# A change to a kernel

A Trainium2 kernel in Tile. Each change is traced through the code before it is run; then its result is given, and at the end why.

## The inputs

From the reference program:

~~~python
kernel_name = 'mk_recurrent_d2_jaxref_r8_3048f7'
~~~

The reference program's inputs, by name, type and shape:

~~~text
L0_attn_x: float32 [16, 512, 128]
L0_attn_w_in: float32 [256, 128]
L0_attn_b_in: float32 [256]
L0_attn_w_a: float32 [128, 1, 32]
L0_attn_b_a: float32 [128]
L0_attn_w_b: float32 [128, 1, 32]
L0_attn_b_b: float32 [128]
L0_attn_w_out: float32 [128, 256]
L0_attn_b_out: float32 [128]
L0_ffn_wqkv: float32 [2, 128, 1536]
L0_ffn_q_scale: float32 [2, 64]
L0_ffn_k_scale: float32 [2, 64]
L0_ffn_wo: float32 [2, 512, 128]
L0_ffn_ln_g: float32 [2, 128]
L0_ffn_ln_b: float32 [2, 128]
L0_ffn_w1: float32 [2, 128, 682]
L0_ffn_b1: float32 [2, 682]
L0_ffn_w2: float32 [2, 341, 128]
L0_ffn_b2: float32 [2, 128]
L1_attn_Wq: float32 [128, 128]
L1_attn_bq: float32 [128]
L1_attn_Wk: float32 [128, 128]
L1_attn_bk: float32 [128]
L1_attn_Wv: float32 [128, 128]
L1_attn_bv: float32 [128]
L1_attn_Wo: float32 [128, 128]
L1_attn_bo: float32 [128]
L1_ffn_gamma_x: float32 [128]
L1_ffn_gamma_slot: float32 [128]
L1_ffn_slot_embeds: float32 [8, 64, 128]
L1_ffn_w1: float32 [128, 512]
L1_ffn_w2: float32 [512, 128]
~~~

## The kernel

This version passes the check below. Parts that the changes do not touch are left out, as marked.

~~~python
from contextlib import ExitStack
import numpy as np
import concourse.bass as bass
import concourse.tile as tile
from concourse import mybir
from concourse.masks import make_identity
F32 = mybir.dt.float32
F32R = mybir.dt.float32r
AF = mybir.ActivationFunctionType
ALU = mybir.AluOpType
AX = mybir.AxisListType
PSUM = bass.MemoryType.PSUM
DRAM = bass.MemoryType.DRAM
T = 512
D = 128
NW = 6
WS = 96
HID = 341
CH = [(0, 128), (128, 128), (256, 85)]
BIG = 1.0e30
ISQ8 = 1.0 / float(np.sqrt(8.0))
SQ128 = float(np.sqrt(128.0))
NBUF = {
    "s0": 2, "q0": 4, "B0": 2, "hT0": 2, "wq0": 2, "rt0": 2, "kT0": 2, "qT0": 2, "y0": 2, "lg0": 1, "wc0": 1, "o0": 1, "pt0": 1, "xi0": 3,
    "sa": 4, "qka": 2, "QSc": 3, "KSc": 3, "mmc": 1,
    "sd": 5, "ond": 1,
    "sb": 2, "Db": 1, "gmb": 2, "xrb": 2, "xTb": 1, "slb": 1, "prb": 1,
}
NPSUM = {"pq": 1, "sc": 1, "x": 1, "y": 1, "a": 1, "s1": 1, "s2": 1, "pv": 1}
TAGS = {"pq0": "pq", "pq1": "pq", "sc0": "sc", "sc1": "sc", "tr0": "x", "tr1": "y", "aA": "a", "aS1": "a", "aS2": "a", "aM": "a", "s1": "s1", "s2": "s2", "pv": "pv"}
TAIL = {
    ("aA", 2): ["tr0"], ("aA", 1): ["tr0"], ("aM", 2): ["tr1"], ("aM", 1): ["tr1"],
    ("s1", 1): ["s1", "pq0"], ("s2", 1): ["s2", "sc0"], ("s2", 2): ["s2", "sc0"],
}
TLS = True
CONV = 1.8
CONV0 = -0.2
TOT = {"C": 204.0, "P": 11.0, "L0": 93.0, "A": 24.0, "S1": 57.0, "S2": 52.6, "M": 33.0}
PLAN = [['L0', 0.0, 0.98], ['L0b', 1.4137, 0.98], ['A', 2.6025, 0.5], ['S1', 3.27875, 0.9696], ['S2', 3.8427842671143075, 0.98], ['M', 3.2785282551938075, 0.95]]
def tables():
# ... lines 41 to 46 left out
    power = (t - f(T // 2)) / f(32.0)
    sc = base[None, :] ** power[:, None]
    cos, sin = np.cos(fr), np.sin(fr)
    rot = np.stack(
        [
            np.concatenate([cos * sc, cos * sc], 1),
            np.concatenate([-sin * sc, sin * sc], 1),
            np.concatenate([cos / sc, cos / sc], 1),
            np.concatenate([-sin / sc, sin / sc], 1),
        ]
    ).astype(f)
# ... lines 58 to 77 left out
    for p in range(2):
        mask[:64, p] = m0 if p == 0 else m
        mask[64:, p] = m
    rot = np.ascontiguousarray(rot.reshape(4, 4, 128, 64).transpose(2, 0, 1, 3)).reshape(128, 1024)
    return rot, rope, mask.reshape(128, 256), col
def bc_row(ap, parts):
    return ap.rearrange("(o d) -> o d", o=1).to_broadcast([parts, ap.shape[0]])
def body(ctx, tc, a):
    nc = tc.nc
    NB = a["x"].shape[0]
    V, S, G, PE = nc.vector, nc.scalar, nc.gpsimd, nc.tensor
    dma = nc.sync.dma_start
    bcp = NW * NB
    const = ctx.enter_context(tc.tile_pool(name="const", bufs=1))
    dram = ctx.enter_context(tc.tile_pool(name="dram", bufs=1, space=DRAM))
    psb = ctx.enter_context(tc.tile_pool(name="psB", bufs=1, space=PSUM))
    def pst(par, nm):
        g = TAGS[("s1", "s2", "aA", "pv")[par]]
        return psb.tile([128, 512], F32, tag=g, name=nm, bufs=NPSUM[g])
    s0d = dram.tile([NB, T, D], F32, name="s0d")
    xnd = dram.tile([NB, 128, 512], F32, name="xnd")
    xnTd = dram.tile([NB, 128, 512], F32, name="xnTd")
    part = dram.tile([WS // 4, bcp, 512], F32, name="part")
    ident = const.tile([128, 128], F32, name="ident")
    make_identity(nc, ident)
    mhalf = const.tile([128, 16], F32, name="mhalf")
    G.memset(mhalf, -0.5)
    def layer_stats(pool, src, par, nm):
        st = pool.tile([128, 4, 6], F32, tag=f"st{par}", name=f"st{nm}")
        mv = pool.tile([128, 4, 2], F32, tag=f"mv{par}", name=f"mv{nm}")
        for p in range(4):
            V.bn_stats(st[:, p, :], src[:, p, :])
            V.bn_aggr(mv[:, p, :], st[:, p, :])
        ve = pool.tile([128, 4], F32, tag=f"ve{par}", name=f"ve{nm}")
        V.tensor_scalar(ve, mv[:, :, 1], 1e-5, None, ALU.add)
        rs = pool.tile([128, 4], F32, tag=f"rs{par}", name=f"rs{nm}")
        G.tensor_tensor(rs, ve, mhalf[:, 0:4], ALU.pow)
        return mv, rs
    def normalise(dst, src, mv, rs):
        for p in range(4):
            V.tensor_scalar(dst[:, p, :], src[:, p, :], mv[:, p, 0:1], rs[:, p : p + 1], ALU.subtract, ALU.mult)
    def transpose4(dst, src, par, nm, eng):
        pt = pst(par, nm)
        for p in range(4):
            PE.transpose(pt[:, p * 128 : p * 128 + 128], src(p), ident)
        eng(dst, pt)
    wo = const.tile([128, 2, 4, 128], F32, name="wo")
    w1h = const.tile([128, 2, 2 * HID], F32R, name="w1h")
    w1l = const.tile([128, 2, 2 * HID], F32R, name="w1l")
    w2 = const.tile([128, 2, 3, 128], F32, name="w2")
    b1 = const.tile([128, 2, 2, 3], F32, name="b1")
    rot = const.tile([128, 2, 2, 4, 2, 64], F32, name="rot")
    maskf = const.tile([128, 2, 128], F32, name="maskf")
    wqd = dram.tile([2, 4, 128, 2, 384], F32R, name="wqd")
    wk0 = ctx.enter_context(tc.tile_pool(name="wk0", bufs=2))
    hbuf, vbuf = [], []
    for l in range(2):
        t = wk0.tile([128, 4, 128], F32, name=f"hbuf{l}", bufs=1)
# ... lines 136 to 138 left out
        for i in range(2):
            v = wk0.tile([128, 4, 2, 65], F32, name=f"vbuf{l}{i}", bufs=1)
            vs = wk0.tile([128, 4, 2, 65], F32, name=f"vsbuf{l}{i}", bufs=1)
            for t in (v, vs):
                G.memset(t[:, :, :, 64:65], 1.0)
            G.memset(vs[0:64, 0], 0.0)
            vb.append((v, vs))
        vbuf.append(vb)
    qks, Vts = {}, []
    mxd = dram.tile([2, 4, 2, 2048], F32R, name="mxd")
    scq = dram.tile([2, 512, 512], F32R, name="scq")
    sck = dram.tile([2, 512, 2, 512], F32R, name="sck")
    x1d = dram.tile([4, T, D], F32, name="x1d")
    pools = {"0": wk0}
    cnt = [0, 0]
    def mk(sid, b, dflt):
        def tl(shape, tag, dt=F32):
            cnt[0] += 1
            tg = f"{tag}{sid}"
            return pools[sid].tile(shape, dt, tag=tg, name=f"{tag}{sid}_{b}_{cnt[0]}", bufs=NBUF.get(tg, 2))
        def pt_(nm, tag=dflt):
            cnt[0] += 1
            alt = TAIL.get((tag, NB - b))
            if alt:
                tag = alt[cnt[1] % len(alt)]
                cnt[1] += 1
            return psb.tile([128, 512], F32, tag=TAGS[tag], name=f"{nm}{sid}_{b}_{cnt[0]}", bufs=NPSUM[TAGS[tag]])
        def quad(src, nm, tag=dflt):
            pt = pt_(nm, tag)
            for p in range(4):
                PE.transpose(pt[:, p * 128 : p * 128 + 128], src(p), ident)
            return pt
        def split(pt, tag):
            t = tl([128, 2, 512], tag, F32R)
            S.copy(t[:, 0, :], pt)
            V.tensor_tensor(t[:, 1, :], pt, t[:, 0, :].bitcast(F32), ALU.subtract)
            return t
        return tl, pt_, quad, split
    def mm3(out, lh, ll, rh, rl, start=True, stop=True):
        PE.matmul(out, lh, rh, start=start, stop=False)
        PE.matmul(out, lh, rl, start=False, stop=False)
        PE.matmul(out, ll, rh, start=False, stop=stop)
    def setup():
        tl, pt_, quad, split = mk("0", 0, "tr0")
        lg = tl([128, 4], "lg")
        dma(out=lg, in_=a["lgb"])
        dma(out=b1.rearrange("p l k j -> p (l k j)"), in_=a["b1p"])
        wcol = tl([128, 1], "wc")
        dma(out=wcol, in_=a["wcol"])
        dma(out=maskf.rearrange("p i k -> p (i k)"), in_=a["mask"])
        qkb = tl([128, 2, 2, 64], "q")
        dma(out=qkb.rearrange("p l i d -> p (l i d)"), in_=bc_row(a["qks"], 128))
        V.tensor_scalar(qkb[:, :, 0, :], qkb[:, :, 0, :], 8.0, None, ALU.mult)
        rt = tl([128, 4, 4, 64], "rt")
        dma(out=rt.rearrange("p i n d -> p (i n d)"), in_=a["rot"])
        yield 1
        for l in range(2):
            for i in range(4):
                sc = qkb[:, l, i // 2, :]
                if i % 2:
                    for k in range(2):
                        V.tensor_tensor(
                            rot[:, l, 1, :, i // 2, 32 * k : 32 * k + 32], rt[:, i, :, 32 * k : 32 * k + 32],
                            sc[:, None, 32 - 32 * k : 64 - 32 * k].to_broadcast([128, 4, 32]), ALU.mult,
                        )
                else:
                    V.tensor_tensor(rot[:, l, 0, :, i // 2, :], rt[:, i], sc[:, None, :].to_broadcast([128, 4, 64]), ALU.mult)
            for c in range(4):
                w = tl([128, 384], "s")
                dma(out=w, in_=a["wqkv"][l, :, 384 * c : 384 * c + 384])
                wt = tl([128, 2, 384], "wq", F32R)
                V.tensor_copy(wt[:, 0, :], w)
                V.tensor_tensor(wt[:, 1, :], w, wt[:, 0, :].bitcast(F32), ALU.subtract)
                dma(out=wqd[l, c].bitcast(F32), in_=wt.bitcast(F32))
                yield 1
            dma(out=wo[:, l], in_=a["wo"][l].rearrange("(c p) d -> p c d", p=128))
            w1 = tl([128, 2 * HID], "rt")
            dma(out=w1, in_=a["w1"][l])
            dma(out=w2[:, l].rearrange("p j d -> p (j d)"), in_=a["w2p"][l])
            V.tensor_scalar(w2[:, l, 2, :], w2[:, l, 2, :], wcol, None, ALU.mult)
            for k in range(2):
                for j, (r, n) in enumerate(CH):
                    pb = pt_("pb")
                    PE.matmul(pb[:n, 0:1], w1[:, k * HID + r : k * HID + r + n], lg[:, 2 * l + 1 : 2 * l + 2], start=True, stop=True)
                    V.tensor_tensor(b1[:n, l, k, j : j + 1], b1[:n, l, k, j : j + 1], pb[:n, 0:1], ALU.add)
            V.tensor_scalar(w1, w1, lg[:, 2 * l : 2 * l + 1], None, ALU.mult)
            V.tensor_copy(w1h[:, l, :], w1)
            V.tensor_tensor(w1l[:, l, :], w1, w1h[:, l, :].bitcast(F32), ALU.subtract)
            yield 1
    def load_x(tl, b, tag):
        x = tl([128, 4, 128], tag)
        dma(out=x, in_=a["x"][b].rearrange("(n p) d -> p n d", p=128))
        return x
    def layer(b, l, box):
        tl, pt_, quad, split = mk("0", b, f"tr{l}")
        if l == 0:
            xf = tl([128, 4, 128], "xi")
            dma(out=xf, in_=xnd[b].rearrange("t (p d) -> t p d", p=4))
            box[b] = xf
        xf = box[b]
        def shift(src):
            h = hbuf[l]
            dma(out=h[:, :, 0:64], in_=src[:, :, 0:64])
            dma(out=h[1:128, :, 64:128], in_=src[0:127, :, 64:128])
            dma(out=h[0:1, 1:4, 64:128], in_=src[127:128, 0:3, 64:128])
            return h
        yield 1
        if l == 0:
# ... lines 247 to 249 left out
            dma(out=hs[64:128, 1:512], in_=xnTd[b, 64:128, 0:511])
        else:
            hs = pt_("hT")
            PE.matmul(hs[64:128, 0:1], ident[0:64, 64:128], ident[0:64, 0:1], start=True, stop=True)
            for p in range(4):
                n = 128 if p < 3 else 127
                PE.transpose(hs[0:64, p * 128 : p * 128 + 128], xf[:, p, 0:64], ident)
                PE.matmul(hs[64:128, p * 128 + 1 : p * 128 + 1 + n], xf[:n, p, 64:128], ident[:n, :n], start=True, stop=True)
        hT = split(hs, "hT")
        oT = tl([128, 4, 512], "B")
        yield 2
        def proj(c):
# ... lines 262 to 264 left out
            rt = tl([128, 4, 4, 64], "rt")
            v, vs = vbuf[l][c % 2]
            for p2 in range(0, 4, 2):
                qk = tl([128, 2, 256], "q")
                for i in range(2):
                    p = p2 + i
                    pq = pt_("pq", f"pq{l}")
                    cs = slice(p * 128, p * 128 + 128)
                    mm3(pq[:, 0:384], hT[:, 0, cs], hT[:, 1, cs], wq[:, 0, :], wq[:, 1, :])
                    S.copy(qk[:, i, :], pq[:, 0:256])
                    S.copy(v[:, p, :, 0:64], pq[:, 256:384].rearrange("t (h d) -> t h d", h=2))
                    yield 1.3
                ps = slice(p2, p2 + 2)
                V.tensor_tensor(
                    rt[:, ps].rearrange("t p (i h) d -> t p i h d", i=2), qk.rearrange("t p (i h d) -> t p i h d", i=2, h=2),
                    rot[:, l, 0, ps, :, None, :].to_broadcast([128, 2, 2, 2, 64]), ALU.mult,
                )
                t2 = tl([128, 2, 2, 2, 2, 32], "q")
                V.tensor_tensor(
                    t2, qk.rearrange("t p (i h s d) -> t p i h s d", i=2, h=2, s=2)[:, :, :, :, ::-1, :],
                    rot[:, l, 1, ps].rearrange("t p i (s d) -> t p i s d", s=2)[:, :, :, None, :, :].to_broadcast([128, 2, 2, 2, 2, 32]), ALU.mult,
                )
                sq = tl([128, 8, 64], "q")
                S.activation(sq, qk.rearrange("t p (g d) -> t (p g) d", d=64), AF.Square)
                V.tensor_reduce(ss[:, ps, :].rearrange("t p g -> t (p g)"), sq, AX.X, ALU.add)
                rf = rt[:, ps].rearrange("t p g d -> t (p g d)")
                G.tensor_tensor(rf, rf, t2.rearrange("t p i h s d -> t (p i h s d)"), ALU.add)
            dma(out=vs[0:64, 1:4], in_=v[64:128, 0:3])
            dma(out=vs[64:128], in_=v[0:64])
# ... lines 294 to 300 left out
        def turn(c):
            rt, v, vs = pj.pop(c)
            qT = tl([128, 512], "qT")
            S.copy(qT, quad(lambda p: rt[:, p, 0:2, :].rearrange("t g d -> t (g d)"), "qT"))
            yield 1
            kT = tl([128, 512], "kT")
            S.copy(kT, quad(lambda p: rt[:, p, 2:4, :].rearrange("t g d -> t (g d)"), "kT"))
            yield 1
            pj[c] = (qT, kT, v, vs)
        def attend(c):
            qT, kT, v, vs = pj.pop(c)
            o = tl([128, 4, 2, 64], "o")
            for hh in range(2):
                r0 = 64 * hh
                sc = pt_("sc", f"sc{l}")
                s4 = sc.rearrange("t (p k) -> t p k", p=4)
                for u in range(8):
                    q0 = 64 * (u % 2)
                    k0 = 64 * max(u - 1, 0)
                    PE.matmul(
                        s4[q0 : q0 + 64, u // 2, :],
                        qT[r0 : r0 + 64, 64 * u : 64 * u + 64],
                        kT[r0 : r0 + 64, k0 : k0 + 128] if u else kT[r0 : r0 + 64, None, 0:64].to_broadcast([64, 2, 64]),
                        start=True, stop=True,
                    )
                yield 1.2
                m = tl([128, 4], "m")
                pr = tl([128, 4, 128], "s")
                for p in range(4):
                    V.tensor_tensor_reduce(pr[:, p, :], s4[:, p, :], maskf[:, min(p, 1), :], -1.0, BIG, ALU.add, ALU.min, m[:, p : p + 1])
                for p in range(4):
                    S.activation(pr[:, p, :], pr[:, p, :], AF.Exp, bias=m[:, p : p + 1], scale=-1.0)
                yield 1.5
                prT = tl([128, 512], "pt")
                S.copy(prT, quad(lambda p: pr[:, p, :], "prT"))
                yield 0.6
                po3 = pt_("po")[:, 0:260].rearrange("t (p d) -> t p d", p=4)
                for u in range(8):
                    PE.matmul(
                        po3[64 * (u % 2) : 64 * (u % 2) + 64, u // 2, :],
                        prT[:, 64 * u : 64 * u + 64],
                        (v if u % 2 else vs)[:, u // 2, hh, :],
                        start=True, stop=True,
                    )
                ri = tl([128, 4], "ri")
# ... lines 346 to 366 left out
        mv, rs = layer_stats(wk0, h, "_0", f"C{b}{l}")
        hn = tl([128, 4, 128], "s")
        normalise(hn, h, mv, rs)
        yield 3
        hnT = split(quad(lambda p: hn[:, p, :], "hnT"), "hT")
        hh = tl([128, 3, 512], "B")
        G.memset(hh[64:128, 2, :], 16.0)
        yield 2
        for j, (r, n) in enumerate(CH):
            pg = pt_("pg")
            cs = slice(HID + r, HID + r + n)
            mm3(pg[:n], w1h[:, l, cs], w1l[:, l, cs], hnT[:, 0, :], hnT[:, 1, :])
            V.tensor_scalar(hh[:n, j, :], pg[:n], b1[:n, l, 1, j : j + 1], None, ALU.add)
            yield 0.8
        S.activation(hh, hh, AF.Gelu)
        for j, (r, n) in enumerate(CH):
            pa = pt_("pa")
            cs = slice(r, r + n)
            mm3(pa[:n], w1h[:, l, cs], w1l[:, l, cs], hnT[:, 0, :], hnT[:, 1, :])
            V.scalar_tensor_tensor(hh[:n, j, :], pa[:n], b1[:n, l, 0, j : j + 1], hh[:n, j, :], ALU.add, ALU.mult)
            yield 0.8
        pw = pt_("pw2")
        for p in range(4):
            for j, (r, n) in enumerate(CH):
                n1 = 86 if j == 2 else n
                PE.matmul(pw[:, p * 128 : p * 128 + 128], hh[:n1, j, p * 128 : p * 128 + 128], w2[:n1, l, j, :], start=(j == 0), stop=(j == 2))
        V.tensor_tensor(xf, xf, pw.rearrange("t (p d) -> t p d", p=4), ALU.add)
        yield 3
    def pre(b):
        g0 = box.pop(b)
        tl, pt_, quad, split = mk("a", b, "aA")
        x = load_x(tl, b, "s")
        s0 = tl([128, 4, 128], "s")
        dma(out=s0, in_=s0d[b].rearrange("(n p) d -> p n d", p=128))
        th = tl([128, 4, 128], "s")
        S.activation(th, g0, AF.Tanh, scale=0.5)
        V.scalar_tensor_tensor(th, th, 1.0, g0, ALU.add, ALU.mult)
        G.tensor_tensor(th, th, s0, ALU.mult)
        x1 = tl([128, 4, 128], "s")
        V.scalar_tensor_tensor(x1, th, 0.5, x, ALU.mult, ALU.add)
        dma(out=x1d[b % 4].rearrange("(n p) d -> p n d", p=128), in_=x1)
        yield 3
        mv, rs = layer_stats(pools["a"], x1, "_a", f"D{b}")
        xn1 = tl([128, 4, 128], "s")
        normalise(xn1, x1, mv, rs)
        nn = tl([128, 4], "nn")
        V.tensor_tensor(nn, mv[:, :, 1], rs, ALU.mult)
        V.tensor_tensor(nn, nn, rs, ALU.mult)
        V.tensor_scalar(nn, nn, 128.0, 1e-24, ALU.mult, ALU.max)
        rr = tl([128, 4], "rr")
        G.tensor_tensor(rr, nn, mhalf[:, 0:4], ALU.pow)
        V.tensor_scalar(rr, rr, SQ128, None, ALU.mult)
        xr = mk("b", b, "aM")[0]([128, 4, 129], "xr")
        G.memset(xr[:, :, 128:129], 1.0)
        for p in range(4):
            V.tensor_scalar(xr[:, p, 0:128], xn1[:, p, :], rr[:, p : p + 1], None, ALU.mult)
        xrs[b] = xr
        yield 3
        xnT = tl([128, 512], "s")
        S.copy(xnT, quad(lambda p: xn1[:, p, :], "xnT"))
        yield 1
        qk = [tl([128, 4, 128], "qk") for _ in range(2)]
        Vt = Vts[b % 2]
        for p in range(4):
            py = pt_("py")
            PE.matmul(py[:, :384], xnT[:, p * 128 : p * 128 + 128], wl1, start=True, stop=True)
            yb = tl([128, 48, 4, 2], "s")
            V.tensor_tensor(yb.rearrange("t h i e -> t (h i e)"), py[:, :384], bl1, ALU.add)
            t1 = tl([128, 48, 2, 4], "s")
            t2 = tl([128, 48, 2, 4], "s")
            for k_, t in ((0, t1), (1, t2)):
                G.tensor_tensor(
                    t, yb[:, :, None, :, k_].to_broadcast([128, 48, 2, 4]),
                    rope[:, k_, p].rearrange("t (a i) -> t a i", a=2)[:, None, :, :].to_broadcast([128, 48, 2, 4]), ALU.mult,
                )
            t1f = t1.rearrange("t h a i -> t (h a i)")
            t2f = t2.rearrange("t h a i -> t (h a i)")
            for i in range(2):
                G.tensor_tensor(qk[i][:, p, :], t1f[:, 128 * i : 128 * i + 128], t2f[:, 128 * i : 128 * i + 128], ALU.add)
            G.tensor_tensor(
                Vt[:, p, 0:144].rearrange("t (h r) -> t h r", r=9)[:, :, 0:8], t1f[:, 256:384].rearrange("t (h i) -> t h i", i=8),
                t2f[:, 256:384].rearrange("t (h i) -> t h i", i=8), ALU.add,
            )
            yield 2
        sc_ = (
            scq[b % 2].rearrange("(a s j r) t -> s j a r t", a=8, s=2, j=4),
            sck[b % 2].rearrange("(a s j r) c t -> s j c a r t", a=8, s=2, j=4),
        )
        for i in range(2):
            pq = quad(lambda p: qk[i][:, p, :], "pqk")
            hi = tl([128, 512], "s", F32R)
            S.copy(hi, pq)
            lo = tl([128, 512], "s", F32R)
            V.tensor_tensor(lo, pq, hi.bitcast(F32), ALU.subtract)
            for j, t in enumerate((hi, lo, hi) if i else (hi, hi, lo)):
                for k_ in range(2):
                    dst = sc_[1][k_, j, k_] if i else sc_[0][k_, j]
                    dma(out=dst.bitcast(F32), in_=t[64 * k_ : 64 * k_ + 64].bitcast(F32))
            yield 3
    def first(b):
        tl, pt_, quad, split = mk("c", b, "aS1")
        for G_ in range(4):
            QS = tl([128, 512], "QS", F32R)
            KS = tl([128, 2, 512], "KS", F32R)
            for t, src in ((QS, scq), (KS, sck)):
                G.dma_start(out=t, in_=src[b % 2, 128 * G_ : 128 * G_ + 128])
            mx = tl([128, 4, 4], "mx")
            yield 2
            for qt in range(4):
                for g in range(4):
                    sc = pt_("s1", "s1")
                    r0 = 64 * (g // 2)
                    PE.matmul(sc, QS[r0 : r0 + 64, qt * 128 : qt * 128 + 128], KS[r0 : r0 + 64, g % 2, :], start=True, stop=True)
                    V.tensor_reduce(mx[:, g, qt : qt + 1], sc, AX.X, ALU.max)
                    yield 0.7
            pm = pt_("pm")
            PE.transpose(pm[:16, 0:128], mx.rearrange("t g q -> t (g q)"), ident)
            mm = tl([16, 2, 128], "mm", F32R)
            S.activation(mm[:, 0, :], pm[:16, 0:128], AF.Copy, scale=-1.0)
            V.scalar_tensor_tensor(mm[:, 1, :], pm[:16, 0:128], -1.0, mm[:, 0, :].bitcast(F32), ALU.mult, ALU.subtract)
            dst = mxd[b % 2, G_]
            dma(out=dst.rearrange("j (n t) -> n j t", t=128).bitcast(F32), in_=mm.bitcast(F32))
            for j in range(2):
                G.dma_start(out=QS.rearrange("(g r) t -> r g t", r=32)[24 + j], in_=dst[j].rearrange("(g t) -> g t", g=4))
            qks[b, G_] = (QS, KS)
            yield 1
    def second(b):
        tl, pt_, quad, split = mk("d", b, "aS2")
        on = tl([128, 4, 2, 4, 2, 8], "on")
        Vt = Vts[b % 2]
        for G_ in range(4):
            QS, KS = qks.pop((b, G_))
            pv = pt_("pv", "pv")
            for kt in range(4):
                es = []
                for g in range(4):
                    sc = pt_("s2", "s2")
                    r0 = 64 * (g // 2)
                    PE.matmul(sc, KS[r0 : r0 + 64, g % 2, kt * 128 : kt * 128 + 128], QS[r0 : r0 + 64, :], start=True, stop=True)
                    e = tl([128, 512], "s")
                    S.activation(e, sc, AF.Exp, scale=ISQ8)
                    es.append(e)
                    yield 0.6
                for g in range(4):
                    hd = 8 * (g % 2) + 2 * G_ + g // 2
                    q = 2 * (g % 2) + g // 2
                    PE.matmul(
                        pv[32 * q : 32 * q + 32, :], Vt[:, kt, 9 * hd : 9 * hd + 32], es[g],
                        start=(kt == 0), stop=(kt == 3),
                    )
            ou = tl([128, 512], "s")
            S.copy(ou, pv)
            yield 0.5
            pu4 = quad(lambda p: ou[:, p * 128 : p * 128 + 128], "pu").rearrange("t (p g r) -> t p g r", p=4, g=4)
            ri = tl([128, 4, 4], "ri1")
            V.reciprocal(ri, pu4[:, :, :, 8])
            V.tensor_tensor(
                on[:, :, :, G_].rearrange("t p s h r -> t p s (h r)"), pu4[:, :, :, 0:8],
                ri[:, :, :, None].to_broadcast([128, 4, 4, 8]), ALU.mult,
            )
            yield 0.8
        x1 = tl([128, 4, 128], "s")
        dma(out=x1, in_=x1d[b % 4].rearrange("(n p) d -> p n d", p=128))
        o5 = on.rearrange("t p s a h (i e) -> t p (s a h) i e", e=2)
        t1 = tl([128, 4, 16, 2, 4], "s")
        t2 = tl([128, 4, 16, 2, 4], "s")
        for k_, t in ((0, t1), (1, t2)):
            for hf in range(2):
                G.tensor_tensor(
                    t[:, :, :, hf, :], o5[:, :, :, :, k_],
                    rope[:, 2 + k_, :, None, 4 * hf : 4 * hf + 4].to_broadcast([128, 4, 16, 4]), ALU.mult,
                )
        ao = tl([128, 4, 128], "s")
        G.tensor_tensor(ao.rearrange("t p c -> t (p c)"), t1.rearrange("t p h a i -> t (p h a i)"), t2.rearrange("t p h a i -> t (p h a i)"), ALU.add)
        yield 3
        aoT = tl([128, 512], "s")
        S.copy(aoT, quad(lambda p: ao[:, p, :], "aoT"))
        pw = pt_("pwo")
        for p in range(4):
            PE.matmul(pw[:, p * 128 : p * 128 + 128], aoT[:, p * 128 : p * 128 + 128], wol1, start=True, stop=True)
        s1 = tl([128, 4, 128], "s")
        V.tensor_tensor(s1, pw.rearrange("t (p d) -> t p d", p=4), bol1[:, None, :].to_broadcast([128, 4, 128]), ALU.add)
        yield 2
        gm, rc = prs.pop(b)
        G.tensor_tensor(s1, s1, gm, ALU.mult)
        for p in range(4):
            V.scalar_tensor_tensor(x1[:, p, :], s1[:, p, :], rc[:, p : p + 1], x1[:, p, :], ALU.mult, ALU.add)
        yield 2
        dma(out=a["out"][b].rearrange("(n p) d -> p n d", p=128), in_=x1)
        yield 0
    def moe(b, xrs, prs):
        xr = xrs.pop(b)
        tl, pt_, quad, split = mk("b", b, "aM")
        xrT = split(quad(lambda p: xr[:, p, 0:128], "xrT"), "xT")
        yield 1
        Dx = tl([128, 4, 512], "D")
        for k_ in range(4):
            pl = pt_("plT")
            cs = slice(k_ * 128, k_ * 128 + 128)
            mm3(pl, seh[:, cs], sel[:, cs], xrT[:, 0, :], xrT[:, 1, :])
            m = tl([128, 1], "m")
            V.tensor_reduce(m, pl, AX.X, ALU.max, negate=True)
            e = tl([128, 512], "s")
            S.activation(e, pl, AF.Exp, bias=m)
            pe = pt_("plTT")
            for p in range(4):
                PE.transpose(pe[:, p * 128 : p * 128 + 128], e[:, p * 128 : p * 128 + 128], ident)
            S.copy(Dx[:, :, cs], pe.rearrange("t (p s) -> t p s", p=4))
            yield 2
        sl = tl([128, 4, 128], "sl")
        for s2 in range(2):
            psl = pt_("psl")
            for i in range(2):
                st_ = 2 * s2 + i
                for p in range(4):
                    PE.matmul(psl[:, i * 129 : i * 129 + 129], Dx[:, p, st_ * 128 : st_ * 128 + 128], xr[:, p, :], start=(p == 0), stop=(p == 3))
            rc = tl([128, 2], "rc")
            V.reciprocal(rc, psl[:, 0:258].rearrange("s (i d) -> s i d", i=2)[:, :, 128])
            for i in range(2):
                S.activation(sl[:, 2 * s2 + i, :], psl[:, i * 129 : i * 129 + 128], AF.Copy, scale=rc[:, i : i + 1])
            yield 2
        slT = tl([128, 512], "s")
        S.copy(slT, quad(lambda p: sl[:, p, :], "slT"))
        yield 1
        hf_ = tl([128, 4, 512], "D")
        for j in range(4):
            ph = pt_("ph")
            PE.matmul(ph, wf1[:, j * 128 : j * 128 + 128], slT, start=True, stop=True)
            S.copy(hf_[:, j, :], ph)
            yield 1
        S.activation(hf_, hf_, AF.Gelu)
        yield 1
        prx = tl([128, 4, 129], "pr")
        G.memset(prx[:, :, 128:129], 1.0)
        pp = pt_("pp")
        for st_ in range(4):
            for j in range(4):
                PE.matmul(pp[:, st_ * 128 : st_ * 128 + 128], hf_[:, j, st_ * 128 : st_ * 128 + 128], wf2[:, j, :], start=(j == 0), stop=(j == 3))
        S.copy(prx[:, :, 0:128], pp.rearrange("s (a d) -> s a d", a=4))
        gm = tl([128, 4, 128], "gm")
# ... lines 607 to 629 left out
    def conv():
        with ExitStack() as st:
            big = st.enter_context(tc.tile_pool(name="big", bufs=1))
            wk = st.enter_context(tc.tile_pool(name="wk", bufs=2))
            winT = big.tile([128, 256], F32, name="winT")
            dma(out=winT, in_=a["w_inT"])
            binb = big.tile([128, 2, 128], F32, name="binb")
            for k in range(2):
                dma(out=binb[:, :, 64 * k : 64 * k + 64], in_=bc_row(a["b_in"], 128).rearrange("p (k c j) -> p k c j", k=2, c=2)[:, k])
            bab = big.tile([bcp, 2, 128], F32, name="bab")
            dma(out=bab[:, 0, :], in_=bc_row(a["b_a"], bcp))
            dma(out=bab[:, 1, :], in_=bc_row(a["b_b"], bcp))
            woutT = big.tile([128, 2, 128], F32, name="woutT")
# ... lines 643 to 645 left out
            boutb = big.tile([bcp, 128], F32, name="boutb")
            dma(out=boutb, in_=bc_row(a["b_out"], bcp))
            Z = big.tile([128, 128, WS], F32, name="Z")
            xnTs = []
            for i in range(2):
                t = big.tile([128, 32 + T + 64], F32, name=f"xnTp{i}")
                V.memset(t, 0.0)
                xnTs.append(t)
            for ck in range(2):
                wc = winT.rearrange("p (k c j) -> p c k j", k=2, c=2)[:, ck]
                for b in range(NB):
                    xnT = xnTs[b % 2]
                    if ck == 0:
                        xt = wk.tile([128, 4, 128], F32, tag="xA", name=f"xA{b}")
# ... lines 660 to 683 left out
                for g in range(13):
                    c0 = 5 * g
                    n = min(5, 64 - c0)
                    tp = wk.tile([128, 2, 5, WS], F32, tag="toep", name=f"toep{ck}_{g}")
                    res = []
                    for k, nm in enumerate(("wpad_a", "wpad_b")):
# ... lines 690 to 695 left out
                        cv = wk.tile([bcp, 5, WS], F32, tag=f"cv{k}", name=f"cv{ck}_{g}_{k}", bufs=1)
# ... lines 697 to 702 left out
                        th = wk.tile([bcp, 5, WS], F32, tag=f"th{k}", name=f"th{ck}_{g}_{k}", bufs=1)
# ... lines 704 to 711 left out
                for q in range(WS // 4):
# ... lines 713 to 716 left out
                    yt = wk.tile([128, 4, bcp], F32, tag="yt", name=f"yt{ck}_{q}")
                    S.copy(yt, ptv)
                    so = wk.tile([bcp, 512], F32, tag="so", name=f"so{ck}_{q}")
# ... lines 720 to 730 left out
                    else:
                        V.tensor_tensor(
                            so.rearrange("p (i d) -> p i d", i=4), po[:bcp].rearrange("p (i d) -> p i d", i=4),
                            boutb[:, None, :].to_broadcast([bcp, 4, 128]), ALU.add,
                        )
                        dma(out=part[q], in_=so)
# ... lines 737 to 739 left out
    def late():
        nonlocal rope, wl1, bl1, wol1, bol1, wf1, wf2, seh, sel
        const2 = ctx.enter_context(tc.tile_pool(name="const2", bufs=1))
        pers = ctx.enter_context(tc.tile_pool(name="pers", bufs=1))
        for i in range(2):
            Vt = pers.tile([128, 4, 168], F32, name=f"Vt{i}")
            G.memset(Vt, 1.0)
            Vts.append(Vt)
        wk1 = ctx.enter_context(tc.tile_pool(name="wk1", bufs=2))
        for k in "abcd":
            pools[k] = wk1
        def tmp(shape, nm):
            return wk1.tile(shape, F32, tag="sa", name=nm, bufs=NBUF["sa"])
        ow = tmp([128, 512], "ow")
        V.memset(ow, 1.0)
        zw = tmp([128, 512], "zw")
        V.memset(zw, 0.0)
        for i in range(2):
            q5 = scq[i].rearrange("(a s j r) t -> s j a r t", a=8, s=2, j=4)
            k5 = sck[i].rearrange("(a s j r) c t -> s j c a r t", a=8, s=2, j=4)
            for k in range(2):
                dma(out=q5[k, 3].bitcast(F32), in_=zw[0:64])
                for q in range(4):
                    dma(out=sck[i, 128 * q : 128 * q + 128, k].bitcast(F32), in_=zw)
            for k in range(2):
                dma(out=k5[k, 3, k, :, 0:2].bitcast(F32), in_=ow[0:16])
        rope = const2.tile([128, 4, 4, 8], F32, name="rope")
        wl1 = const2.tile([128, 384], F32, name="wl1")
        bl1 = const2.tile([128, 384], F32, name="bl1")
        wol1 = const2.tile([128, 128], F32, name="wol1")
        bol1 = const2.tile([128, 128], F32, name="bol1")
        wf1 = const2.tile([128, 512], F32, name="wf1")
        wf2 = const2.tile([128, 4, 128], F32, name="wf2")
        seh = const2.tile([128, 512], F32R, name="seh")
        sel = const2.tile([128, 512], F32R, name="sel")
        for i in range(4):
            dma(out=rope[:, i], in_=a["rope"][i].rearrange("(n p) d -> p n d", p=128))
        for i, nm in enumerate("qkv"):
            dma(out=wl1[:, i * 128 : i * 128 + 128], in_=a[f"W{nm}T"])
            dma(out=bl1[:, i * 128 : i * 128 + 128], in_=bc_row(a[f"b{nm}"], 128))
        dma(out=wol1, in_=a["WoT"])
        dma(out=bol1, in_=bc_row(a["bo"], 128))
        dma(out=wf1, in_=a["wf1"])
        dma(out=wf2, in_=a["wf2"].rearrange("(j p) d -> p j d", p=128))
        gx = const2.tile([128, 2], F32, name="gx")
        dma(out=gx[:, 0:1], in_=a["gamma_x"].rearrange("(p o) -> p o", o=1))
        dma(out=gx[:, 1:2], in_=a["gamma_slot"].rearrange("(p o) -> p o", o=1))
        V.tensor_scalar(wf1, wf1, gx[:, 0:1], None, ALU.mult)
        gg = const2.tile([128, 1], F32, name="gg")
        V.tensor_tensor(gg, gx[:, 0:1], gx[:, 1:2], ALU.mult)
        se = tmp([128, 4, 128], "se")
        dma(out=se, in_=a["slots"].rearrange("(n p) d -> p n d", p=128))
        sq = tmp([128, 4, 128], "sesq")
        ss = const2.tile([128, 4], F32, name="sess")
# ... lines 794 to 796 left out
        sr = const2.tile([128, 4], F32, name="sesr")
# ... lines 798 to 820 left out
        t, k, b, nm, ln, gen = heapq.heappop(heap)
# ... lines 822 to 825 left out
def arrays_of(inputs):
    g = lambda n: np.ascontiguousarray(np.asarray(inputs[n]))
    tr = lambda n: np.ascontiguousarray(np.asarray(inputs[n]).T)
    rot, rope, mask, wcol = tables()
    b1p = np.zeros((128, 2, 2, 3), np.float32)
    w2p = np.zeros((2, 128, 3, 128), np.float32)
    for j, (r, n) in enumerate(CH):
        for k in range(2):
            b1p[:n, :, k, j] = g("L0_ffn_b1")[:, k * HID + r : k * HID + r + n].T
        w2p[:, :n, j] = g("L0_ffn_w2")[:, r : r + n]
    w2p[:, 85, 2] = g("L0_ffn_b2")
    lgb = np.stack([g("L0_ffn_ln_g"), g("L0_ffn_ln_b")], 1).reshape(4, 128).T
    def wpad(n):
        w = np.asarray(inputs[n])
        return np.pad(w.reshape(w.shape[0], w.shape[2]), ((0, 0), (96, 96)))
    return {
        "x": g("L0_attn_x"),
        "w_inT": tr("L0_attn_w_in"),
        "b_in": g("L0_attn_b_in"),
        "wpad_a": wpad("L0_attn_w_a"),
        "b_a": g("L0_attn_b_a"),
        "wpad_b": wpad("L0_attn_w_b"),
        "b_b": g("L0_attn_b_b"),
        "w_outT": tr("L0_attn_w_out"),
        "b_out": g("L0_attn_b_out"),
        "wqkv": np.ascontiguousarray(g("L0_ffn_wqkv").reshape(2, 128, 3, 4, 128).transpose(0, 1, 3, 2, 4)).reshape(2, 128, 1536),
        "wo": g("L0_ffn_wo"),
        "w1": g("L0_ffn_w1"),
        "WqT": tr("L1_attn_Wq"),
        "bq": g("L1_attn_bq"),
        "WkT": tr("L1_attn_Wk"),
        "bk": g("L1_attn_bk"),
        "WvT": tr("L1_attn_Wv"),
        "bv": g("L1_attn_bv"),
        "WoT": tr("L1_attn_Wo"),
        "bo": g("L1_attn_bo"),
        "gamma_x": g("L1_ffn_gamma_x"),
        "gamma_slot": g("L1_ffn_gamma_slot"),
        "slots": g("L1_ffn_slot_embeds").reshape(512, 128),
        "wf1": g("L1_ffn_w1"),
        "wf2": g("L1_ffn_w2"),
        "b1p": b1p.reshape(128, 12),
        "w2p": w2p.reshape(2, 128, 384),
        "lgb": np.ascontiguousarray(lgb),
        "qks": np.stack([g("L0_ffn_q_scale"), g("L0_ffn_k_scale")], 1).reshape(256),
        "rot": rot,
        "rope": rope,
        "mask": mask,
        "wcol": wcol,
    }
def program(arrays):
    import concourse.bacc as bacc
    nc = bacc.Bacc("TRN2", target_bir_lowering=False, num_devices=1)
    a = {}
    named = {}
    for k, v in arrays.items():
        named[f"in_{k}_dram"] = v
        a[k] = nc.dram_tensor(f"in_{k}_dram", v.shape, mybir.dt.from_np(v.dtype), kind="ExternalInput").ap()
    a["out"] = nc.dram_tensor("out_0_dram", arrays["x"].shape, F32, kind="ExternalOutput").ap()
    with tile.TileContext(nc, schedule_with_timeline_sim=TLS) as tc, ExitStack() as ctx:
        body(ctx, tc, a)
    return nc, named
def kernel(**inputs):
    from concourse.bass_utils import run_bass_kernel_spmd
    nc, named = program(arrays_of(inputs))
    r = run_bass_kernel_spmd(nc, [named], core_ids=[0])
    return r.results[0]["out_0_dram"]
~~~

## The check

Each version is built for the chip and then run in the instruction-level simulator with its race detector on. The run must end, and the outputs must be finite and agree with the reference within bounds. A version can fail by a data race, a semaphore race, a deadlock, NaN or inf, wrong values, a read of memory that it has not written, or a refusal by the build. The simulator fills memory that was never written with NaN and refuses most reads of bytes that still belong to an earlier tile. Tile gives a tile its slot at its first write; tiles of one tag take their slots in the order in which the code first writes them, while other ready work may be reordered; a deadlock over slots is found when the kernel is built.

## Change 1, to the kernel above

~~~diff
--- before.py
+++ after.py
@@ -23,15 +23,11 @@
 NBUF = {
     "s0": 2, "q0": 4, "B0": 2, "hT0": 2, "wq0": 2, "rt0": 2, "kT0": 2, "qT0": 2, "y0": 2, "lg0": 1, "wc0": 1, "o0": 1, "pt0": 1, "xi0": 3,
     "sa": 4, "qka": 2, "QSc": 3, "KSc": 3, "mmc": 1,
-    "sd": 5, "ond": 1,
+    "sd": 3, "ed": 3, "ond": 1,
     "sb": 2, "Db": 1, "gmb": 2, "xrb": 2, "xTb": 1, "slb": 1, "prb": 1,
 }
-NPSUM = {"pq": 1, "sc": 1, "x": 1, "y": 1, "a": 1, "s1": 1, "s2": 1, "pv": 1}
-TAGS = {"pq0": "pq", "pq1": "pq", "sc0": "sc", "sc1": "sc", "tr0": "x", "tr1": "y", "aA": "a", "aS1": "a", "aS2": "a", "aM": "a", "s1": "s1", "s2": "s2", "pv": "pv"}
-TAIL = {
-    ("aA", 2): ["tr0"], ("aA", 1): ["tr0"], ("aM", 2): ["tr1"], ("aM", 1): ["tr1"],
-    ("s1", 1): ["s1", "pq0"], ("s2", 1): ["s2", "sc0"], ("s2", 2): ["s2", "sc0"],
-}
+NPSUM = {"g": 4, "s1": 1, "s2": 1, "pv": 1}
+TAIL = {("s1", 1): ["s1", "g"]}
 TLS = True
 CONV = 1.8
 CONV0 = -0.2
@@ -92,8 +88,17 @@
     dram = ctx.enter_context(tc.tile_pool(name="dram", bufs=1, space=DRAM))
     psb = ctx.enter_context(tc.tile_pool(name="psB", bufs=1, space=PSUM))
     def pst(par, nm):
-        g = TAGS[("s1", "s2", "aA", "pv")[par]]
+        g = ("s1", "pv", "s2", "s2")[par]
+        if g == "s2":
+            return pair(nm)[:, 0, :]
         return psb.tile([128, 512], F32, tag=g, name=nm, bufs=NPSUM[g])
+    def pair(nm):
+        return psb.tile([128, 2, 512], F32, tag="s2", name=nm, bufs=NPSUM["s2"])
+    def behind(later, earlier):
+        tc.add_manual_dep(
+            later.ins, earlier.ins.name, mybir.DependencyInfo(mybir.DependencyClass.NoSync, mybir.DependencyReason.DATA),
+            reason="one group",
+        )
     s0d = dram.tile([NB, T, D], F32, name="s0d")
     xnd = dram.tile([NB, 128, 512], F32, name="xnd")
     xnTd = dram.tile([NB, 128, 512], F32, name="xnTd")
@@ -147,11 +152,11 @@
     qks, Vts = {}, []
     mxd = dram.tile([2, 4, 2, 2048], F32R, name="mxd")
     scq = dram.tile([2, 512, 512], F32R, name="scq")
-    sck = dram.tile([2, 512, 2, 512], F32R, name="sck")
+    sck = dram.tile([2, 512, 512], F32R, name="sck")
     x1d = dram.tile([4, T, D], F32, name="x1d")
     pools = {"0": wk0}
     cnt = [0, 0]
-    def mk(sid, b, dflt):
+    def mk(sid, b, dflt="g"):
         def tl(shape, tag, dt=F32):
             cnt[0] += 1
             tg = f"{tag}{sid}"
@@ -162,7 +167,7 @@
             if alt:
                 tag = alt[cnt[1] % len(alt)]
                 cnt[1] += 1
-            return psb.tile([128, 512], F32, tag=TAGS[tag], name=f"{nm}{sid}_{b}_{cnt[0]}", bufs=NPSUM[TAGS[tag]])
+            return psb.tile([128, 512], F32, tag=tag, name=f"{nm}{sid}_{b}_{cnt[0]}", bufs=NPSUM[tag])
         def quad(src, nm, tag=dflt):
             pt = pt_(nm, tag)
             for p in range(4):
@@ -179,7 +184,7 @@
         PE.matmul(out, lh, rl, start=False, stop=False)
         PE.matmul(out, ll, rh, start=False, stop=stop)
     def setup():
-        tl, pt_, quad, split = mk("0", 0, "tr0")
+        tl, pt_, quad, split = mk("0", 0)
         lg = tl([128, 4], "lg")
         dma(out=lg, in_=a["lgb"])
         dma(out=b1.rearrange("p l k j -> p (l k j)"), in_=a["b1p"])
@@ -230,7 +235,7 @@
         dma(out=x, in_=a["x"][b].rearrange("(n p) d -> p n d", p=128))
         return x
     def layer(b, l, box):
-        tl, pt_, quad, split = mk("0", b, f"tr{l}")
+        tl, pt_, quad, split = mk("0", b)
         if l == 0:
             xf = tl([128, 4, 128], "xi")
             dma(out=xf, in_=xnd[b].rearrange("t (p d) -> t p d", p=4))
@@ -268,7 +273,7 @@
                 qk = tl([128, 2, 256], "q")
                 for i in range(2):
                     p = p2 + i
-                    pq = pt_("pq", f"pq{l}")
+                    pq = pt_("pq")
                     cs = slice(p * 128, p * 128 + 128)
                     mm3(pq[:, 0:384], hT[:, 0, cs], hT[:, 1, cs], wq[:, 0, :], wq[:, 1, :])
                     S.copy(qk[:, i, :], pq[:, 0:256])
@@ -312,7 +317,7 @@
             o = tl([128, 4, 2, 64], "o")
             for hh in range(2):
                 r0 = 64 * hh
-                sc = pt_("sc", f"sc{l}")
+                sc = pt_("sc")
                 s4 = sc.rearrange("t (p k) -> t p k", p=4)
                 for u in range(8):
                     q0 = 64 * (u % 2)
@@ -394,7 +399,7 @@
         yield 3
     def pre(b):
         g0 = box.pop(b)
-        tl, pt_, quad, split = mk("a", b, "aA")
+        tl, pt_, quad, split = mk("a", b)
         x = load_x(tl, b, "s")
         s0 = tl([128, 4, 128], "s")
         dma(out=s0, in_=s0d[b].rearrange("(n p) d -> p n d", p=128))
@@ -416,7 +421,7 @@
         rr = tl([128, 4], "rr")
         G.tensor_tensor(rr, nn, mhalf[:, 0:4], ALU.pow)
         V.tensor_scalar(rr, rr, SQ128, None, ALU.mult)
-        xr = mk("b", b, "aM")[0]([128, 4, 129], "xr")
+        xr = mk("b", b)[0]([128, 4, 129], "xr")
         G.memset(xr[:, :, 128:129], 1.0)
         for p in range(4):
             V.tensor_scalar(xr[:, p, 0:128], xn1[:, p, :], rr[:, p : p + 1], None, ALU.mult)
@@ -450,7 +455,7 @@
             yield 2
         sc_ = (
             scq[b % 2].rearrange("(a s j r) t -> s j a r t", a=8, s=2, j=4),
-            sck[b % 2].rearrange("(a s j r) c t -> s j c a r t", a=8, s=2, j=4),
+            sck[b % 2].rearrange("(a s j r) t -> s j a r t", a=8, s=2, j=4),
         )
         for i in range(2):
             pq = quad(lambda p: qk[i][:, p, :], "pqk")
@@ -460,14 +465,13 @@
             V.tensor_tensor(lo, pq, hi.bitcast(F32), ALU.subtract)
             for j, t in enumerate((hi, lo, hi) if i else (hi, hi, lo)):
                 for k_ in range(2):
-                    dst = sc_[1][k_, j, k_] if i else sc_[0][k_, j]
-                    dma(out=dst.bitcast(F32), in_=t[64 * k_ : 64 * k_ + 64].bitcast(F32))
+                    dma(out=sc_[i][k_, j].bitcast(F32), in_=t[64 * k_ : 64 * k_ + 64].bitcast(F32))
             yield 3
     def first(b):
-        tl, pt_, quad, split = mk("c", b, "aS1")
+        tl, pt_, quad, split = mk("c", b)
         for G_ in range(4):
             QS = tl([128, 512], "QS", F32R)
-            KS = tl([128, 2, 512], "KS", F32R)
+            KS = tl([128, 512], "KS", F32R)
             for t, src in ((QS, scq), (KS, sck)):
                 G.dma_start(out=t, in_=src[b % 2, 128 * G_ : 128 * G_ + 128])
             mx = tl([128, 4, 4], "mx")
@@ -475,8 +479,8 @@
             for qt in range(4):
                 for g in range(4):
                     sc = pt_("s1", "s1")
-                    r0 = 64 * (g // 2)
-                    PE.matmul(sc, QS[r0 : r0 + 64, qt * 128 : qt * 128 + 128], KS[r0 : r0 + 64, g % 2, :], start=True, stop=True)
+                    rs = slice(32 * g, 32 * g + 32)
+                    PE.matmul(sc, QS[rs, qt * 128 : qt * 128 + 128], KS[rs, :], start=True, stop=True)
                     V.tensor_reduce(mx[:, g, qt : qt + 1], sc, AX.X, ALU.max)
                     yield 0.7
             pm = pt_("pm")
@@ -491,29 +495,40 @@
             qks[b, G_] = (QS, KS)
             yield 1
     def second(b):
-        tl, pt_, quad, split = mk("d", b, "aS2")
+        tl, pt_, quad, split = mk("d", b)
         on = tl([128, 4, 2, 4, 2, 8], "on")
         Vt = Vts[b % 2]
         for G_ in range(4):
             QS, KS = qks.pop((b, G_))
             pv = pt_("pv", "pv")
+            def values(kt, es, after):
+                for g in (2, 3, 0, 1):
+                    hd = 8 * (g % 2) + 2 * G_ + g // 2
+                    q = 2 * (g % 2) + g // 2
+                    mm = PE.matmul(
+                        pv[32 * q : 32 * q + 32, :], Vt[:, kt, 9 * hd : 9 * hd + 32], es[g // 2][:, g % 2, :],
+                        start=(kt == 0), stop=(kt == 3),
+                    )
+                    if after is not None:
+                        behind(mm, after)
+                    after = mm
+            held = None
             for kt in range(4):
                 es = []
-                for g in range(4):
-                    sc = pt_("s2", "s2")
-                    r0 = 64 * (g // 2)
-                    PE.matmul(sc, KS[r0 : r0 + 64, g % 2, kt * 128 : kt * 128 + 128], QS[r0 : r0 + 64, :], start=True, stop=True)
-                    e = tl([128, 512], "s")
+                for h in range(2):
+                    sc = pair(f"s2d_{b}_{G_}_{kt}_{h}")
+                    for i in range(2):
+                        rs = slice(64 * h + 32 * i, 64 * h + 32 * i + 32)
+                        mm = PE.matmul(sc[:, i, :], KS[rs, kt * 128 : kt * 128 + 128], QS[rs, :], start=True, stop=True)
+                    if held:
+                        values(*held, mm)
+                        held = None
+                    e = tl([128, 2, 512], "e")
                     S.activation(e, sc, AF.Exp, scale=ISQ8)
                     es.append(e)
-                    yield 0.6
-                for g in range(4):
-                    hd = 8 * (g % 2) + 2 * G_ + g // 2
-                    q = 2 * (g % 2) + g // 2
-                    PE.matmul(
-                        pv[32 * q : 32 * q + 32, :], Vt[:, kt, 9 * hd : 9 * hd + 32], es[g],
-                        start=(kt == 0), stop=(kt == 3),
-                    )
+                    yield 1.2
+                held = (kt, es)
+            values(*held, None)
             ou = tl([128, 512], "s")
             S.copy(ou, pv)
             yield 0.5
@@ -556,7 +571,7 @@
         yield 0
     def moe(b, xrs, prs):
         xr = xrs.pop(b)
-        tl, pt_, quad, split = mk("b", b, "aM")
+        tl, pt_, quad, split = mk("b", b)
         xrT = split(quad(lambda p: xr[:, p, 0:128], "xrT"), "xT")
         yield 1
         Dx = tl([128, 4, 512], "D")
@@ -573,7 +588,7 @@
                 PE.transpose(pe[:, p * 128 : p * 128 + 128], e[:, p * 128 : p * 128 + 128], ident)
             S.copy(Dx[:, :, cs], pe.rearrange("t (p s) -> t p s", p=4))
             yield 2
-        sl = tl([128, 4, 128], "sl")
+        sl = tl([128, 4, 128], "pr")
         for s2 in range(2):
             psl = pt_("psl")
             for i in range(2):
@@ -756,13 +771,11 @@
         V.memset(zw, 0.0)
         for i in range(2):
             q5 = scq[i].rearrange("(a s j r) t -> s j a r t", a=8, s=2, j=4)
-            k5 = sck[i].rearrange("(a s j r) c t -> s j c a r t", a=8, s=2, j=4)
+            k5 = sck[i].rearrange("(a s j r) t -> s j a r t", a=8, s=2, j=4)
             for k in range(2):
                 dma(out=q5[k, 3].bitcast(F32), in_=zw[0:64])
-                for q in range(4):
-                    dma(out=sck[i, 128 * q : 128 * q + 128, k].bitcast(F32), in_=zw)
-            for k in range(2):
-                dma(out=k5[k, 3, k, :, 0:2].bitcast(F32), in_=ow[0:16])
+                dma(out=k5[k, 3, :, 2:8].bitcast(F32), in_=zw[0:48])
+                dma(out=k5[k, 3, :, 0:2].bitcast(F32), in_=ow[0:16])
         rope = const2.tile([128, 4, 4, 8], F32, name="rope")
         wl1 = const2.tile([128, 384], F32, name="wl1")
         bl1 = const2.tile([128, 384], F32, name="bl1")
~~~

### Trace

1. The diff, hunk by hunk.
 - `NBUF`: `"sd"` goes from 5 to 3 and `"ed": 3` is new.
 - PSUM: `NPSUM` becomes g 4, s1, s2, pv one each; `TAGS` goes and `TAIL` shrinks.
 - `pst` maps to s1, pv, s2, s2. `pair` makes a two-bank s2 tile, and `behind` adds a NoSync edge.
 - `sck` loses its c dimension; its fills in `pre` and `late` follow.
 - `mk` defaults to tag g in `setup`, `layer`, `pre`, `first`, `second` and `moe`.
 - `first`: `KS` is [128,512] and the contraction is 32 rows.
 - `second`: paired scores, tag `ed`, and `values` held back one kt.
 - `moe`: `sl` moves to tag `prb`.

2. PSUM space. g takes 4 banks, s1 one, s2 two ([128,2,512] fp32 is 4 KiB per partition), pv one. The total is 8 banks of 2 KiB, which is exactly what exists.

3. SBUF in `wk1`, per partition. `sd` drops 2 × 2 KiB, `ed` adds 3 × 4 KiB, `KSc` drops 3 × 2 KiB, and `slb` drops 2 KiB. The net is -4 + 12 - 6 - 2 = 0 KiB, so no space refusal comes from here.

4. Does the 32-row contraction keep the scores? Rows are `(a s j r)` with sizes 8, 2, 4, 8, so each 128-row block has two a and two s, 32 rows per pair. g = 2·a_local + s gives rows 32g to 32g+31. `second` uses `64 * h + 32 * i`, so g = 2h + i, and `es[g // 2][:, g % 2, :]` picks that pair. `hd = 8*(g%2) + 2*G_ + g//2` agrees. The old zero half in `KS` contributed nothing, so dropping it loses nothing.

5. Is every byte of `sck` written? `pre` fills j = 0, 1, 2 for both k_. In `late`, `k5[k, 3, :, 2:8]` takes 48 zero rows (8 × 6) and `k5[k, 3, :, 0:2]` takes 16 rows of ones. All eight r of j = 3 are covered, and `KS` reads only these rows.

6. Do the row tiles collide in PSUM? The Trainium skill's PSUM page says that two row tiles must not write one bank × quadrant at once. In a pair, i = 0 writes `sc[:, 0, :]` and i = 1 writes `sc[:, 1, :]`; each is 512 fp32, one bank. The next pair reuses s2 only after the `AF.Exp` that reads it. In `first`, each score tile is read by `tensor_reduce` before its slot is reused. Row starts 0, 32, 64 and 96 are the tile positions that the TensorE page gives. This closes.

7. Accumulation in pv. Each q owns one 32-partition quadrant, started at kt = 0 and stopped at kt = 3. Reordering g to 2, 3, 0, 1 leaves each quadrant's own kt order alone, and the first matmul of a later kt follows a score matmul traced after the previous values. The `behind` calls pass the later instruction and the name of the earlier one. With that direction the edges follow the order of the code.

8. Can `ed` with 3 slots hold up? At kt = 0, e0 and e1 take two slots. At kt = 1, h = 0, the scores come, then `values(*held, mm)`, then e2 takes the third slot. At h = 1, e3 takes a slot that the values of kt = 0 freed. kt = 2 repeats this; after kt = 3, `values(*held, None)` frees the last two. The s2 slot needed by the score at kt = 1 is freed by the exp of e1, which already has a slot. No cycle arises.

9. g with four slots. In the printed lines nearly every g tile is read out before the next `yield`. The exception is `sc` in `attend`, held over `yield 1.2`; two layer streams make two such tiles. Four slots leave room. `attend`, `proj` and `conv` are partly left out, so a longer hold there, and the sharing of s2 by `pst` 2 and 3, cannot be settled.

10. `prb` has one slot. `sl` is last read by `quad(lambda p: sl[:, p, :], "slT")`, before `G.memset(prx[:, :, 128:129], 1.0)`. The printed users therefore follow one another.

11. Are three `sd` slots enough for the end of `second`? `tl(..., "s")` with sid d gives tag `sd`, with `bufs=NBUF.get(tg, 2)` = 3. The users are `ou` four times, then `x1`, `t1`, `t2`, `ao`, `aoT`, `s1`. An `ou` dies after its `pu` transposes, so three slots serve the G_ loop on the first trip, a middle trip and the last.

12. After the loop, first writes in code order run as follows.
 - `dma(out=x1, ...)`: x1 takes a slot. Its last uses are `V.scalar_tensor_tensor(x1[:, p, :], s1[:, p, :], ...)` and the output DMA.
 - k_ = 0: `G.tensor_tensor(t[:, :, :, hf, :], ...)` writes t1, the second slot.
 - k_ = 1: the same line writes t2, the third slot.
 - `G.tensor_tensor(ao..., t1..., t2..., ALU.add)` is the first write of ao, which needs a fourth.

13. Can one of the three be free by then? t1 and t2 are read by the very instruction that writes ao, so their releases come after it. x1 is released after the output DMA, which needs `s1`, which needs `pw`, which needs `aoT`, which needs `ao`. So ao waits for a release that waits for ao.

14. Could reordering help? x1 precedes t1, t2 and ao within the tag, so it cannot get its slot later than they do. The old count of 5 covered the four live tiles; the exponentials moved to `ed`, but this tail was not altered. The cycle exists at b = 0 already, on every schedule.

15. Weighing. Scores, `sck` coverage, banks, `ed` and SBUF space close on printed lines; the hidden uses of g and s2 stay open. The `sd` cycle is certain: four tiles must be live in three slots. The forecast is a deadlock over slots, found while the kernel is built, before any value is computed.

Verdict before the run: it deadlocks (chance of passing: 4 in 100).

### Result

The version deadlocked.

~~~text
DeadlockException: Deadlock detected!
Tile xi0_6_2324_12529 (needed by I-12530, InstDMACopy from kernel.py::241) is waiting for a slot of tag 'xi0' of pool 'wk0' (bufs=3); all of that tag's slots are held by xi0_3_788_5998, xi0_4_1250_7949, xi0_5_1787_10239.
Tile wq0_5_1803_10297 (needed by I-10298, InstDMACopy from kernel.py::268) is waiting for a slot of tag 'wq0' of pool 'wk0' (bufs=2); all of that tag's slots are held by wq0_3_1621_9534, wq0_3_1725_9958.
Tile xrb_4_2675_14025 (needed by I-14026, InstMemset from kernel.py::425) is waiting for a slot of tag 'xrb' of pool 'wk1' (bufs=2); all of that tag's slots are held by xrb_2_1601_9445, xrb_3_2138_11735.
Tile sd_0_1594_9407 (needed by I-9408, InstTensorTensor from kernel.py::555) is waiting for a slot of tag 'sd' of pool 'wk1' (bufs=3); all of that tag's slots are held by sd_0_1591_9399, sd_0_1592_9401, sd_0_1593_9402.
Tile B0_4_1711_9906 (needed by I-9907, InstMemset from kernel.py::378) is waiting for a slot of tag 'B0' of pool 'wk0' (bufs=2); all of that tag's slots are held by B0_3_1452_8832, B0_4_1258_7973.
Tile s1c_1_1815_10336 (needed by I-10337, InstMatmult from kernel.py::483) is waiting for a slot of tag 's1' of pool 'psB' (bufs=1); all of that tag's slots are held by s1c_1_1808_10308.
Tile mxc_1_1790_10245 (needed by I-10310, InstTensorReduce from kernel.py::484) is waiting for a slot of tag 'mxc' of pool 'wk1' (bufs=2); all of that tag's slots are held by mxc_1_1513_9056, mxc_1_1664_9703.
If the tiles on a line above must be live at the same time, raise bufs= for their tag or give some of them another tag.
  line 903, in kernel: nc, named = program(arrays_of(inputs))
  line 898, in program: with tile.TileContext(nc, schedule_with_timeline_sim=TLS) as tc, ExitStack() as ctx:
~~~

## Trying a fix

Steps 12 to 14 found this fault: sd_0_1594_9407 is `ao`, first written by the InstTensorTensor I-9408 at line 555; the three held tiles 1591, 1592 and 1593 are `x1`, `t1` and `t2`. The repair must give `ao` a slot outside `sd`.

~~~diff
--- before.py
+++ after.py
@@ -552,5 +552,5 @@
                     rope[:, 2 + k_, :, None, 4 * hf : 4 * hf + 4].to_broadcast([128, 4, 16, 4]), ALU.mult,
                 )
-        ao = tl([128, 4, 128], "s")
+        ao = tl([128, 4, 128], "e")
         G.tensor_tensor(ao.rearrange("t p c -> t (p c)"), t1.rearrange("t p h a i -> t (p h a i)"), t2.rearrange("t p h a i -> t (p h a i)"), ALU.add)
         yield 3
~~~

All exponentials are consumed before this tail, so `ao` can take an `ed` slot; it needs 2 KiB of that slot's 4 KiB, and the space total stays unchanged. The add then frees `t1` and `t2` for `aoT` and `s1`, while `x1` keeps the third `sd` slot. The other waits probably followed from the blocked g tile of `aoT`. The left-out users of g and s2 remain the risk of a hidden second fault. Chance of passing: 83 in 100.

The patched version passed the check.

The run confirms that the slot cycle is gone and that no second fault showed in the check; the patched version was not run on a chip. The patch cures the fault. The try's sentence that the repair "must" give `ao` a slot outside `sd` is too strict: with `"sd": 4` the four tiles would each have a slot as well, at 2 KiB more per partition in `wk1`, and the printed text does not show whether that room exists. The patch gives up a little room: `ao` holds one of the three `ed` slots until its transposes are done, so a next batch's exponentials have two until then. The forecast's "probably" about the other waits fits the pass, which does not trace them one by one.

## Why change 1 failed

The rule is that an instruction's output needs a slot while its inputs still hold theirs, so tiles that must be live together need that many slots in their tag. It comes from the dependencies in the code and from the message. Before the change, `"sd": 5` covered the four tiles live at the add.

On a chip. The build stops while the instructions are being ordered, so no program exists and nothing reaches a chip.

The trace in hindsight. The forecast of a deadlock was right, and by the right cause. Steps 11 to 14 decided it and hold: they listed the users of `sd` after the loop and counted the live tiles against the slots.

Recounted: PSUM 4 + 1 + 2 + 1 = 8 banks; SBUF -4 + 12 - 6 - 2 = 0 KiB; 48 + 16 = 64 rows for j = 3 and each `k`.

Step 9 left the hidden uses of g and s2 open, and step 7 took the direction of `behind` on trust. The failing run does not settle the hidden uses of g. The patched version keeps both unchanged and passed, so neither makes this check fail.

To carry over. When a change cuts a tag's `bufs` because one group of tiles moved to a new tag, list every other user of that tag and count how many are live at the instruction that writes the next one, its own inputs included.
